# A change to a kernel

A Trainium2 kernel in Tile for eight cores. Each change is traced through the code before it is run; then its result is given, and at the end why.

## The inputs

From the reference program:

~~~python
kernel_name = 'mk_recurrent_d1_jaxref_r2_92911a'
~~~

The reference program's inputs, by name, type and shape, before any split over the cores:

~~~text
L0_attn_x: bfloat16 [4, 1024, 1024]
L0_attn_Wq: bfloat16 [1024, 1024]
L0_attn_Wk: bfloat16 [256, 1024]
L0_attn_Wv: bfloat16 [256, 1024]
L0_attn_Wo: bfloat16 [1024, 1024]
L0_ffn_in_gamma: bfloat16 [1024]
L0_ffn_in_beta: bfloat16 [1024]
L0_ffn_agg_w: bfloat16 [1024, 1024]
L0_ffn_agg_b: bfloat16 [1024]
L0_ffn_pn_gamma: bfloat16 [1024]
L0_ffn_pn_beta: bfloat16 [1024]
L0_ffn_d1_w: bfloat16 [1024, 4096]
L0_ffn_d1_b: bfloat16 [4096]
L0_ffn_d2_w: bfloat16 [4096, 1024]
L0_ffn_d2_b: bfloat16 [1024]
L0_ffn_bc_w: bfloat16 [1024, 1024]
L0_ffn_bc_b: bfloat16 [1024]
L0_ffn_gate_w: bfloat16 [1024, 1024]
L0_ffn_gate_b: bfloat16 [1024]
L0_ffn_out_gamma: bfloat16 [1024]
L0_ffn_out_beta: bfloat16 [1024]
~~~

## The kernel

This version passes the check below. Parts that the changes do not touch are left out, as marked.

~~~python
import numpy as np
import concourse.bass as bass
import concourse.tile as tile
from concourse import bass_isa, mybir
from concourse.masks import make_identity
from concourse.libnrt import (
    PhysicalAddress,
    get_dma_mask_from_physical,
    logical_to_physical_core_id,
)
F32 = mybir.dt.float32
BF16 = mybir.dt.bfloat16
AF = mybir.ActivationFunctionType
OP = mybir.AluOpType
# ... lines 15 to 38 left out
def route(arm, rank):
    lg = arm.logical
    dst = logical_to_physical_core_id(lg - lg % 8 + rank, arm.node_id_4, trn_type="TRN2")
# ... lines 42 to 52 left out
def kernel(tc, ins, outs):
# ... lines 54 to 59 left out
    V, S, G, T, SP = nc.vector, nc.scalar, nc.gpsimd, nc.tensor, nc.sync
# ... lines 61 to 65 left out
    with ExitStack() as es:
        pool = lambda name, bufs=1: es.enter_context(tc.sbuf_pool(name=name, bufs=bufs))
        const, work = pool("const"), pool("work", 2)
# ... lines 69 to 88 left out
        xt = const.tile([128, 8, 1024], BF16, name="xt", tag="xt")
        xv = x.rearrange("(t p) c -> p t c", p=128)
        wq_n = const.tile([128, 4, 1024], BF16, name="wq_n", tag="natA")
        wk_n = const.tile([128, 1024], BF16, name="wk_n")
        wv_n = const.tile([128, 1024], BF16, name="wv_n")
# ... lines 94 to 102 left out
        bet = const.tile([128, 512], BF16, name="bet")
        rowv = lambda a: a.rearrange("(o f) -> o f", o=1)
        held = []
        def ld(o, in_):
            d = SP.dma_start(out=o, in_=in_)
            if held:
                tc.add_manual_dep(d.ins, held[0].ins.name, mybir.DependencyInfo(mybir.DependencyClass.Sync, mybir.DependencyReason.DATA), reason="keep the DMA queues short for the send")
            return d
        def load(o, in_, n):
            step = 8 // n
            for k in range(0, 8, step):
                ld(o[:, k : k + step], in_[:, k : k + step])
        def ld_x(t):
            ld(xt[:, t, :], xv[:, t, :])
        xr8 = const.tile([8, 128], BF16, name="xr8")
# ... lines 118 to 131 stand in the diff
                ld(d2[:, o, :], kp(i["d2_w"])[:, o, :])
            for t in range(4, 8):
                ld_x(t)
        def loads3():
            load(gw[:], kp(i["gate_w"]), 4)
            load(bw[:], kp(i["bc_w"]), 4)
            ld(gb[:], rowv(i["gate_b"]))
            ld(bcb[:], rowv(i["bc_b"]))
            for t in range(0, 8, 2):
                ld(xh[:, t : t + 2, :], xv[:, t : t + 2, bass.ds(h * 512, 512)])
            ld(gam[:], rowv(i["out_gamma"]).broadcast_to([128, 512]))
            ld(bet[:], rowv(i["out_beta"]).broadcast_to([128, 512]))
            wov = i["Wo"].rearrange("(o p) c -> p o c", p=128)
            for o in range(0, 4, 2):
                ld(wo_n[:, o : o + 2, 0, :], wov[:, o : o + 2, bass.ds(h * 512, 512)])
                ld(wo_n[:, o : o + 2, 1, :], wov[:, o : o + 2, bass.ds(512 - h * 512, 512)])
# ... lines 148 to 151 left out
        at = {}
        for nm in ["in_gamma", "in_beta", "agg_b", "pn_gamma", "pn_beta", "d1_b", "d2_b"]:
            n = i[nm].shape[0] // 128
            S.dma_start(out=prm[0][row : row + n, :] if row < 20 else prm[1][row - 20 : row - 20 + n, :], in_=i[nm].rearrange("(k p) -> k p", p=128))
# ... lines 156 to 162 left out
        ident = const.tile([128, 128], BF16, name="ident")
# ... lines 164 to 170 left out
        G.affine_select(out=m_band0[:], in_=m_band0[:], pattern=[[-1, 128]], compare_op=OP.is_gt, fill=0.0, base=0, channel_multiplier=1)
        G.memset(m_band0[0:4, :], 1.0)
        def ps_s(shape, dt, name):
            return pp.tile(shape, dt, tag="S", bufs=2, name=name)
        def ps_acc(shape, dt, name):
            return pp.tile(shape, dt, tag="acc", bufs=2, name=name)
        def ps_mm(shape, dt, name):
            return pp.tile(shape, dt, tag="mm", bufs=1, name=name)
        alt = {"on": True, "k": 0}
        def ps_b(shape, dt, name):
            alt["k"] ^= 1
            if alt["k"] and (alt["on"] or not chain):
                return (ps_ch if not chain else ps_acc)(shape, dt, name)
            return ps_mm(shape, dt, name)
        def ps_ch(shape, dt, name):
            return pp.tile(shape, dt, tag="ch", bufs=1, name=name)
        prmT = const.tile([128, 48], F32, name="prmT")
        def params(k):
            n = (20, 28)[k]
            ptp = ps_s([128, n], BF16, "ptp")
            T.transpose(ptp[:], prm[k][:, :], ident[0:n, 0:n])
            V.tensor_copy(out=prmT[:, 20 * k : 20 * k + n], in_=ptp[:])
        P = lambda nm: prmT[:, at[nm][0] : at[nm][0] + at[nm][1]]
        perblk = lambda a, n: a.rearrange("p (k o) -> p k o", o=1).broadcast_to([128, a.shape[1], n])
        xnT = const.tile([128, 8, 1024], BF16, name="xnT")
# ... lines 196 to 208 stand in the diff
                if t:
                    tc.add_manual_dep(bn.ins, first_ops[0].ins.name, mybir.DependencyInfo(mybir.DependencyClass.NoSync, mybir.DependencyReason.DATA), reason="the chain's start goes first")
# ... lines 211 to 227 stand in the diff
        woT = const.tile([128, 2, 4, 512], BF16, name="woT")
        th2 = const.tile([128, 2, 8, 4], F32, name="th2")
        th = th2[:, 0]
        def chain_ln(t2, n, dst, eps, twice=False):
            V.tensor_tensor(out=t2[:, 1], in0=t2[:, 0], in1=t2[:, 0], op=OP.mult)
            ps = ps_ch([128, 16 * n], F32, "cps")
            T.matmul(ps[:], lhsT=inv_n[:], rhs=t2.rearrange("p a k b -> p (a k b)"), start=True, stop=True)
            sm = work.tile([128, 2, n], F32, name=f"sm_{n}")
            V.tensor_reduce(out=sm[:], in_=ps[:].rearrange("p (a k b) -> p a b k", a=2, k=8), axis=AX.X, op=OP.add)
            m2 = work.tile([128, n], F32, name=f"m2_{n}")
            V.tensor_tensor(out=m2[:], in0=sm[:, 0], in1=sm[:, 0], op=OP.mult)
            if twice:
                V.tensor_tensor(out=m2[:], in0=sm[:, 1], in1=m2[:], op=OP.subtract)
                V.tensor_scalar(out=m2[:], in0=m2[:], scalar1=1.0 + eps[1], scalar2=eps[0] * eps[1], op0=OP.mult, op1=OP.add)
            else:
                V.scalar_tensor_tensor(out=m2[:], in0=sm[:, 1], scalar=eps, in1=m2[:], op0=OP.add, op1=OP.subtract)
            G.tensor_tensor(out=m2[:], in0=m2[:], in1=nh[:, 0:n], op=OP.pow)
            V.tensor_tensor(out=dst, in0=t2[:, 0], in1=sm[:, 0].rearrange("p (o b) -> p o b", o=1).broadcast_to([128, 8, n]), op=OP.subtract)
            return m2
        chain = []
        def stage(gap, cost):
            return lambda f: chain.append((gap, cost, f))
        def stats_mm(t2, n):
            V.tensor_tensor(out=t2[:, 1], in0=t2[:, 0], in1=t2[:, 0], op=OP.mult)
            ps = ps_ch([128, 16 * n], F32, "cps")
            T.matmul(ps[:], lhsT=inv_n[:], rhs=t2.rearrange("p a k b -> p (a k b)"), start=True, stop=True)
            sm = work.tile([128, 2, n], F32, name=f"sm_{n}")
            V.tensor_reduce(out=sm[:], in_=ps[:].rearrange("p (a k b) -> p a b k", a=2, k=8), axis=AX.X, op=OP.add)
            m2 = work.tile([128, n], F32, name=f"m2_{n}")
# ... lines 257 to 260 left out
        xz = const.tile([128, 8, 1], F32, name="xz")
        xln = const.tile([128, 8, 1], BF16, name="xln")
        identf = const.tile([128, 128], F32, name="identf")
        G.tensor_copy(out=identf[:], in_=ident[:])
# ... lines 265 to 289 left out
        def _():
# ... lines 291 to 293 left out
            inc = cc.remote_dma_broadcast_einops(r_agg[:], atb[:], remote_sem=s_agg, repeat="R p f -> S p R f")
# ... lines 295 to 300 left out
        @stage(4.5, 0.3)
        def _():
            tps = ps_ch([128, 8, 4], F32, "thp")
            for r in range(8):
                T.matmul(tps[:, r, :], lhsT=r_agg[:, r, :], rhs=ident[0:4, 0:4], start=True, stop=True)
            V.tensor_copy(
                out=th.rearrange("p (h m) b -> p h m b", h=2),
                in_=tps[:].rearrange("p (b h) m -> p h m b", h=2),
            )
        def chain_step(step):
            tz = work.tile([128, 8, 4], F32, name="tzc")
            tT = work.tile([128, 8, 4], BF16, name="tT")
            rstd = []
            @stage(1.2, 0.25)
            def _():
                sm, m2 = stats_mm(th2[:], 4)
                V.tensor_tensor(out=tz[:], in0=th, in1=bcol(sm[:, 0], 8), op=OP.subtract)
                V.tensor_tensor(out=tT[:], in0=tz[:], in1=perblk(P("pn_gamma"), 4), op=OP.mult)
                V.scalar_tensor_tensor(out=m2[:], in0=sm[:, 1], scalar=1e-6, in1=m2[:], op0=OP.add, op1=OP.subtract)
                G.tensor_tensor(out=m2[:], in0=m2[:], in1=nh[:, 0:4], op=OP.pow)
# ... lines 321 to 327 stand in the diff
                    for m in range(4):
                        for k in range(8):
                            T.matmul(fps[:, m : m + 1], lhsT=d1[:, k, m * 128 : m * 128 + 128], rhs=pnb[:, k : k + 1], start=k == 0, stop=k == 7)
                    V.tensor_tensor(out=d1b[:], in0=fps[:], in1=P("d1_b"), op=OP.add)
            hg = work.tile([128, 4, 4], BF16, name="hg")
            @stage(1.6, 0.8)
            def _():
                hps = ps_ch([128, 4, 4], F32, "hps")
                for m in range(4):
                    for k in range(8):
                        T.matmul(hps[:, m, :], lhsT=d1[:, k, m * 128 : m * 128 + 128], rhs=tT[:, k, :], start=k == 0, stop=k == 7)
                hs = work.tile([128, 4, 4], F32, name="hs")
                V.tensor_tensor(out=hs[:], in0=hps[:], in1=bcol(rstd[0][:], 4), op=OP.mult)
                V.tensor_tensor(out=hs[:], in0=hs[:], in1=perblk(d1b[:], 4), op=OP.add)
                S.activation(out=hg[:], in_=hs[:], func=AF.Gelu)
            ob = work.tile([32, 128], BF16, name="ob")
            o32 = work.tile([128, 32], BF16, name="o32")
            @stage(2.5, 0.8)
            def _():
                ops = ps_ch([128, 8, 4], F32, "ops")
                for n in range(8):
                    for m in range(4):
                        T.matmul(ops[:, n, :], lhsT=d2[:, m, n * 128 : n * 128 + 128], rhs=hg[:, m, :], start=m == 0, stop=m == 3)
                V.tensor_copy(out=o32[:], in_=ops[:].rearrange("p n b -> p (n b)"))
            @stage(0.5, 0.1)
            def _():
                tp2 = ps_ch([32, 128], BF16, "tp2")
                T.transpose(tp2[:], o32[:], ident[:])
                V.tensor_copy(out=ob[:], in_=tp2[:])
                inc = cc.remote_dma_broadcast_einops(r_d2[step][:], ob[:], remote_sem=s_d2[step], repeat="R p f -> S p R f")
                if step == 0:
                    held[:] = [cc.last_trigger]
                    loads3()
                    held[:] = []
                cc.wait_inc(s_d2[step], inc, acquire=[r_d2[step][:]])
            @stage(4.3, 0.3)
            def _():
                rps = ps_ch([128, 8, 4], F32, "rps")
                for r in range(8):
                    T.matmul(rps[:].rearrange("p n b -> p (n b)"), lhsT=r_d2[step][:, r, :], rhs=ident[0:32, 0:32], start=r == 0, stop=r == 7)
                V.tensor_tensor(out=th, in0=rps[:], in1=th, op=OP.add)
        for step in range(4):
            chain_step(step)
        BCh = const.tile([128, 512], BF16, name="BCh")
        @stage(1.3, 2.4)
        def _():
            tsel = const.tile([128, 8, 4], F32, name="tsel")
            V.tensor_tensor(out=tsel[:], in0=th, in1=sel[:].rearrange("p (o b) -> p o b", o=1).broadcast_to([128, 8, 4]), op=OP.mult)
            town = const.tile([128, 8], F32, name="town")
            V.tensor_reduce(out=town[:], in_=tsel[:], axis=AX.X, op=OP.add)
# ... lines 378 to 380 left out
            for k in range(8):
                T.matmul(bps[:], lhsT=trep[:, k, :], rhs=bw[:, k, :], start=k == 0, stop=False)
            T.matmul(bps[:], lhsT=ones_b[:], rhs=bcb[:], start=False, stop=True)
            V.tensor_scalar(out=BCh[:], in0=bps[:], scalar1=0.5, scalar2=None, op0=OP.mult)
            clock["bc"] = True
# ... lines 386 to 388 left out
        G.memset(va[:], 1.0)
        vs = const.tile([128, 2, 65], BF16, name="vs")
        G.memset(vs[:], 0.0)
# ... lines 392 to 401 left out
        def proj_k(c):
            return parts(
                lambda: ps_b([128, 512], F32, "kps"),
                [lambda ps, k=k: T.matmul(ps[:], lhsT=wkT[:, k, :], rhs=xnT[:, k, c * 512 : c * 512 + 512], start=k == 0, stop=k == 7) for k in range(8)],
                lambda ps: S.copy(out=kT[:, c * 512 : c * 512 + 512], in_=ps[:]), 0.27)
        def proj_v(c):
            def mm(ps, t):
                for k in range(8):
                    T.matmul(ps[:, t], lhsT=xnT[:, k, (c * 4 + t) * 128 : (c * 4 + t) * 128 + 128], rhs=wvT[:, k, :], start=k == 0, stop=k == 7)
            def done(ps):
                S.copy(out=va[:, c * 4 : c * 4 + 4, :, 0:64], in_=ps[:])
                if c == 0:
                    G.tensor_copy(out=vs[0:4], in_=va[0:4, 0])
            return parts(lambda: ps_b([128, 4, 2, 64], F32, "vps"), [lambda ps, t=t: mm(ps, t) for t in range(4)], done, 0.5)
        def proj_q(c, o):
            return parts(
                lambda: ps_b([128, 512], F32, "qps"),
                [lambda ps, k=k: T.matmul(ps[:], lhsT=wqT[:, k, o, :, :].rearrange("p a d -> p (a d)"), rhs=xnT[:, k, c * 512 : c * 512 + 512], start=k == 0, stop=k == 7) for k in range(8)],
                lambda ps: (evac if c == 0 else S.copy)(qT[:, o, c * 512 : c * 512 + 512], ps[:]), 0.27)
        def wq_tr(ob):
            ps = ps_s([128, 8, 128], BF16, "tps")
# ... lines 423 to 429 stand in the diff
        m_band = const.tile([128, 128], BF16, name="m_band")
        G.memset(m_band[:], 1.0)
        G.affine_select(out=m_band[:], in_=m_band[:], pattern=[[-1, 128]], compare_op=OP.is_gt, fill=0.0, base=0, channel_multiplier=1)
        yn = [const.tile([128, len(CH[c]), 4, 128], BF16, name=f"yn{c}") for c in range(NC)]
        yT = [const.tile([128, 4, 128 * len(CH[c])], BF16, name=f"yT{c}") for c in range(NC)]
        rl = const.tile([128, NC, 4, 4], F32, name="rl")
        def attention(c, os):
# ... lines 437 to 439 left out
            for p, o in enumerate(os):
                for kb in range(max(0, ts[0] - 4), ts[-1] + 1):
                    qs = [t for t in ts if kb <= t <= kb + 4]
                    seg.append((kb, qs[0], len(qs), False, o, p if wide else qs[0] - ts[0]))
                qs = [t for t in ts if t >= 5]
                if qs:
                    seg.append((0, qs[0], len(qs), True, o, p if wide else qs[0] - ts[0]))
            seg.sort(key=lambda s: -s[2])
            groups = []
            for s in seg:
                for g in groups:
                    if sum(x[2] for x in g) + s[2] <= 4:
                        g.append(s)
                        break
                else:
                    groups.append([s])
            left = [sum(1 for g in groups for s in g if s[5] <= p < s[5] + s[2]) for p in range(2)]
            st = {"begun": False}
            units = []
            def scores(grp):
                n = sum(s[2] for s in grp) * 128
                sc = ps_s([128, 2, 512], F32, "sc")
                pos = 0
                for kb, t0, nt, sink, o, _ in grp:
                    for e in range(2):
                        T.matmul(sc[:, e, pos : pos + nt * 128], lhsT=kT[e * 64 : e * 64 + 64, kb * 128 : kb * 128 + 128], rhs=qT[e * 64 : e * 64 + 64, o, t0 * 128 : (t0 + nt) * 128], start=True, stop=True)
                    pos += nt * 128
                pt = work.tile([128, 2, 512], BF16, name="pt", bufs=4)
                S.activation(out=pt[:, :, 0:n], in_=sc[:, :, 0:n], func=AF.Exp, scale=0.125)
                def masks():
                    if ("m", id(grp)) in st:
                        return
                    st["m", id(grp)] = True
                    dve(0.4)
                    pos = 0
                    for kb, t0, nt, sink, _, _ in grp:
                        for t in range(t0, t0 + nt):
                            blk = pt[:, :, pos : pos + 128]
                            m = m_diag if t == kb else m_band0 if kb == 0 else m_band
                            if sink or kb < t < kb + 4:
                                pass
                            elif c >= 1:
                                V.tensor_tensor(out=blk, in0=blk, in1=m[:].rearrange("p (o f) -> p o f", o=1).broadcast_to([128, 2, 128]), op=OP.mult)
                            elif t == kb:
                                G.affine_select(out=blk, in_=blk, pattern=[[0, 2], [1, 128]], compare_op=OP.is_ge, fill=0.0, base=0, channel_multiplier=-1)
                            elif t == kb + 4 and kb == 0:
                                G.tensor_tensor(out=blk, in0=blk, in1=m_band0[:].rearrange("p (o f) -> p o f", o=1).broadcast_to([128, 2, 128]), op=OP.mult)
                            elif t == kb + 4:
                                G.affine_select(out=blk, in_=blk, pattern=[[0, 2], [-1, 128]], compare_op=OP.is_gt, fill=0.0, base=0, channel_multiplier=1)
                            pos += 128
                st["f", id(grp)] = masks
                if clock["man"]:
                    after(0.9, masks)
                else:
                    masks()
                st[id(grp)] = pt
            def values(grp, last):
                if not st["begun"]:
                    st["acc"] = ps_acc([128, 2, 2, 65], F32, "acc")
                acc, pt = st["acc"], st[id(grp)]
                st["f", id(grp)]()
                pos = 0
                for kb, t0, nt, sink, _, p in grp:
                    for tt in range(p, p + nt):
                        left[tt] -= 1
                        for e in range(2):
                            rhs = vs[:, e, :] if sink else va[:, kb, e, :]
                            T.matmul(acc[:, tt, e, :], lhsT=pt[:, e, pos : pos + 128], rhs=rhs, start=not st["begun"], stop=left[tt] == 0, skip_group_check=True)
                            st["begun"] = True
                        pos += 128
                def norm():
                    dve(0.43)
                    o = os[0]
                    if wide:
                        r, dst = rl[:, c, o : o + 2, 0:2], yn[c][:, 0, o : o + 2, :]
                    else:
                        r, dst = rl[:, c, o, :].rearrange("p (t e) -> p t e", t=2), yn[c][:, :, o, :]
                    V.reciprocal(out=r, in_=acc[:, :, :, 64])
                    V.tensor_tensor(
                        out=dst.rearrange("p t (e d) -> p t e d", e=2),
                        in0=acc[:, :, :, 0:64],
                        in1=r.rearrange("p t (e x) -> p t e x", x=1).broadcast_to([128, 2, 2, 64]), op=OP.mult)
                if last and clock["man"] and os[-1] < 3:
                    after(0.3, norm)
                elif last:
                    norm()
            for gi, grp in enumerate(groups):
                n = sum(s[2] for s in grp)
                units.append((0.2 + n * 0.08, lambda grp=grp: scores(grp), 0.1 + n * 0.11, lambda grp=grp, last=gi == len(groups) - 1: values(grp, last)))
            return units
        slow = {}
        sl_m = const.tile([128, 512], F32, name="sl_m")
        sl_x = const.tile([128, 512], F32, name="sl_x")
        sl_b = const.tile([128, 128], F32, name="sl_b")
        def safe_rows(ps, c, t, e):
            if not slow:
                slow["s"] = const.tile([128, 6, 512], F32, name="sl_s", tag="d1")
                slow["p"] = const.tile([128, 6, 512], BF16, name="sl_p", tag="d2")
# ... lines 538 to 542 left out
            for j, kb in enumerate(kbs):
                T.matmul(ps[:, j % 2, :], lhsT=kT[hd, kb * 128 : kb * 128 + 128], rhs=qT[hd, :, t * 128 : t * 128 + 128], start=True, stop=True)
                blk = sl_s[:, j, :].rearrange("p (o q) -> p o q", o=4)
                if kb == t - 4 == 0 and j == 0:
                    V.tensor_scalar(out=sl_b[:], in0=m_band0[:], scalar1=1.0, scalar2=-low, op0=OP.subtract, op1=OP.mult)
                    V.tensor_tensor(out=blk, in0=ps[:, j % 2, :].rearrange("p (o q) -> p o q", o=4), in1=sl_b[:].rearrange("p (o q) -> p o q", o=1).broadcast_to([128, 4, 128]), op=OP.add)
                    continue
                V.tensor_copy(out=sl_s[:, j, :], in_=ps[:, j % 2, :])
                if j == 5:
                    G.affine_select(out=blk, in_=blk, pattern=[[0, 4], [0, 128]], compare_op=OP.is_ge, fill=low, base=3, channel_multiplier=-1)
                elif kb == t:
                    G.affine_select(out=blk, in_=blk, pattern=[[0, 4], [1, 128]], compare_op=OP.is_ge, fill=low, base=0, channel_multiplier=-1)
                elif kb == t - 4:
                    G.affine_select(out=blk, in_=blk, pattern=[[0, 4], [-1, 128]], compare_op=OP.is_gt, fill=low, base=0, channel_multiplier=1)
            V.tensor_reduce(out=sl_m[:], in_=sl_s[:, 0:n, :].rearrange("p j f -> p f j"), axis=AX.X, op=OP.max)
            G.partition_all_reduce(sl_x[:], sl_m[:], 128, RED.max)
            V.tensor_tensor(out=sl_s[:, 0:n, :], in0=sl_s[:, 0:n, :], in1=sl_x[:].rearrange("p (j f) -> p j f", j=1).broadcast_to([128, n, 512]), op=OP.subtract)
            S.activation(out=sl_p[:, 0:n, :], in_=sl_s[:, 0:n, :], func=AF.Exp, scale=0.125)
            V.tensor_reduce(out=sl_m[:], in_=sl_p[:, 0:n, :].rearrange("p j f -> p f j"), axis=AX.X, op=OP.add)
            G.partition_all_reduce(sl_x[:], sl_m[:], 128, RED.add)
            V.reciprocal(out=sl_x[:], in_=sl_x[:])
            for j, kb in enumerate(kbs):
                T.matmul(ps[hd, 0, :], lhsT=va[:, kb, e, 0:64], rhs=sl_p[:, j, :], start=j == 0, stop=j == n - 1)
            V.tensor_tensor(out=yT[c][hd, :, (t - CH[c][0]) * 128 : (t - CH[c][0]) * 128 + 128], in0=ps[hd, 0, :].rearrange("p (o q) -> p o q", o=4), in1=sl_x[hd, :].rearrange("p (o q) -> p o q", o=4), op=OP.mult)
# ... lines 567 to 570 left out
        def check_rows(c):
# ... lines 572 to 574 left out
            V.tensor_scalar(out=ok[:, 0], in0=r, scalar1=1e20, scalar2=None, op0=OP.is_le)
            V.scalar_tensor_tensor(out=ok[:, 1], in0=r, scalar=1e-30, in1=ok[:, 0], op0=OP.is_ge, op1=OP.mult)
            V.tensor_reduce(out=okm[:, c : c + 1], in_=ok[:, 1], axis=AX.XY, op=OP.min)
        def check_all(c0):
            ps = (ps_mm if alt["k"] and not chain else ps_ch)([1, 1], F32, "okps")
            T.matmul(ps[:], lhsT=okm[:, c0 : c0 + 1], rhs=inv_n[:, 0:1], start=True, stop=True)
            V.tensor_scalar(out=unsafe[:, c0 : c0 + 1], in0=ps[:], scalar1=0.1249, scalar2=None, op0=OP.is_lt)
        def guard(c):
            bad = nc.values_load(unsafe[0:1, c : c + 1], engines=[ENG.PE, ENG.Activation, ENG.DVE, ENG.Pool] + ([ENG.SP] if waiting else []), min_val=0, max_val=1)
            with tc.If(bad > 0):
                ps = ps_s([128, 2, 512], F32, "slps")
                for t in CH[c]:
                    for e in range(2):
                        safe_rows(ps, c, t, e)
        def y_tr(c):
            nt = len(CH[c])
            ps = ps_s([128, 4, nt, 128], BF16, "yps")
            for o in range(4):
                for t in range(nt):
                    T.transpose(ps[:, o, t, :], yn[c][:, t, o, :], ident[:])
            dve(0.3 * nt)
            V.tensor_copy(out=yT[c][:], in_=ps[:].rearrange("p o t q -> p o (t q)"))
        waiting = []
# ... lines 598 to 607 left out
        uq = const.tile([128, 2, 8, 512], BF16, name="uq", tag="xt")
        u, xq = uq[:, 0], uq[:, 1]
        st2 = const.tile([128, 8, 2], F32, name="st2")
        sg = u
        def gate(t):
            def done(ps):
                S.activation(out=sg[:, t, :], in_=ps[:], func=AF.Tanh, scale=0.5)
                def vec():
                    dve(0.53)
                    V.tensor_scalar(out=sg[:, t, :], in0=sg[:, t, :], scalar1=1.0, scalar2=None, op0=OP.add)
                    V.tensor_scalar(out=xq[:, t, :], in0=xh[:, t, :], scalar1=mr[:, t, 0:1], scalar2=mr[:, t, 1:2], op0=OP.subtract, op1=OP.mult)
                    clock["gates"] += 1
                if clock["man"]:
                    after(0.8, vec)
                else:
                    vec()
            mms = [lambda ps: T.matmul(ps[:], lhsT=ones_b[:], rhs=gb[:], start=True, stop=False)]
            mms += [lambda ps, k=k: T.matmul(ps[:], lhsT=xnT[:, k, t * 128 : t * 128 + 128], rhs=gw[:, k, :], start=False, stop=k == 7) for k in range(8)]
            return parts(lambda: ps_b([128, 512], F32, "gps"), mms, done, 0.27)
        pair = lambda a: a.rearrange("p (o f) -> p o f", o=1).broadcast_to([128, 2, 512])
        def u_a(t):
            ut = u[:, t : t + 2, :]
            V.tensor_tensor(out=ut, in0=ut, in1=pair(BCh[:]), op=OP.mult)
            V.tensor_tensor(out=ut, in0=ut, in1=xq[:, t : t + 2, :], op=OP.add)
        def u_b(t):
            st = work.tile([128, 6], F32, name="st6")
            V.bn_stats(out=st[:], in_=u[:, t, :])
            V.bn_aggr(out=st2[:, t, :], in_=st[:])
        def stats(c):
            s2 = slice(4 * c, 4 * c + 4)
            for arm in tc.SwitchCoreId([ENG.Pool]):
                pa, mask = route(arm, (arm.logical % 8) ^ 1)
                cc.remote_dma(r_st[c][:], st2[:, s2, :], remote_sem=s_st[c], pid=pa.pnc, routing_id=pa.rid, dma_engine_mask=mask)
        def stats_in(c):
# ... lines 642 to 644 left out
            V.tensor_tensor(out=mu[:, s2], in0=own[:, :, 0], in1=oth[:, :, 0], op=OP.add)
            V.tensor_scalar(out=mu[:, s2], in0=mu[:, s2], scalar1=-0.5, scalar2=None, op0=OP.mult)
            V.tensor_tensor(out=df[:, s2], in0=own[:, :, 0], in1=oth[:, :, 0], op=OP.subtract)
            V.tensor_tensor(out=df[:, s2], in0=df[:, s2], in1=df[:, s2], op=OP.mult)
            V.tensor_tensor(out=rs[:, s2], in0=own[:, :, 1], in1=oth[:, :, 1], op=OP.add)
            V.tensor_scalar(out=rs[:, s2], in0=rs[:, s2], scalar1=0.5, scalar2=1e-6, op0=OP.mult, op1=OP.add)
            V.scalar_tensor_tensor(out=rs[:, s2], in0=df[:, s2], scalar=0.25, in1=rs[:, s2], op0=OP.mult, op1=OP.add)
            G.tensor_tensor(out=rs[:, s2], in0=rs[:, s2], in1=nh[:, 0:4], op=OP.pow)
            G.tensor_tensor(out=mu[:, s2], in0=mu[:, s2], in1=rs[:, s2], op=OP.mult)
# ... lines 654 to 656 left out
        g_tz = {}
        def g_a(t):
            for tt in (t, t + 1):
                V.tensor_scalar(out=u[:, tt, :], in0=u[:, tt, :], scalar1=rs[:, tt : tt + 1], scalar2=mu[:, tt : tt + 1], op0=OP.mult, op1=OP.add)
            ut = u[:, t : t + 2, :]
            V.tensor_tensor(out=ut, in0=ut, in1=pair(gam[:]), op=OP.mult)
        def g_b(t):
            ut = u[:, t : t + 2, :]
            V.tensor_tensor(out=ut, in0=ut, in1=pair(bet[:]), op=OP.add)
            def act():
                g_tz[t] = work.tile([128, 2, 512], BF16, name="tz", bufs=2)
                S.activation(out=g_tz[t][:], in_=ut, func=AF.Tanh)
                slack.insert(0, (clock["t"] + 1.4, 0.94, lambda: g_c(t)))
            after(clock["dv"] - clock["t"] + 0.15, act)
        def g_c(t):
            g_done.add(t)
            ut = u[:, t : t + 2, :]
            V.tensor_scalar(out=g_tz[t][:], in0=g_tz[t][:], scalar1=1.0, scalar2=None, op0=OP.add)
            V.tensor_tensor(out=ut, in0=g_tz[t][:], in1=ut, op=OP.mult)
        osb = const.tile([128, 8, 512], BF16, name="outsb", tag="natB")
        wo_p = const.tile([128, 4, 2, 4, 2, 64], BF16, name="wo_p", tag="natA")
        def wo_copy(ob):
            G.tensor_copy(out=wo_p[:, ob], in_=wo_n[:, ob].rearrange("p s (a o d) -> p s o a d", a=2, d=64))
        def wo_tr(ob):
            ps = ps_b([128, 2, 4, 128], BF16, "wops")
            for s in range(2):
                for o in range(4):
                    T.transpose(ps[:, s, o, :], wo_p[:, ob, s, o, :, :].rearrange("p a d -> p (a d)"), ident[:])
            S.copy(out=woT[:, :, :, ob * 128 : ob * 128 + 128], in_=ps[:])
        def out_proj(t):
            c = chunk[t]
            tt = t - CH[c][0]
            def done(ps):
                dve(0.94)
                V.tensor_tensor(out=u[:, t, :], in0=ps[:], in1=u[:, t, :], op=OP.mult)
                V.tensor_tensor(out=osb[:, t, :], in0=u[:, t, :], in1=xh[:, t, :], op=OP.add)
                pend.append((clock["t"] + 2.5, lambda: send_out(t)))
            def alloc():
                while t - t % 2 not in g_done:
                    (slack or later).pop(0)[-1]()
                return ps_b([128, 512], F32, "sps")
            mms = [
                lambda ps, s=s, o=o: T.matmul(ps[:], lhsT=(yT if s == 0 else yo)[c][:, o, tt * 128 : tt * 128 + 128], rhs=woT[:, s, o, :], start=s == 0 and o == 0, stop=s == 1 and o == 3)
# ... lines 700 to 707 left out
        def send_arm(arm, t, hold):
            rows = slice(t * 128, t * 128 + 128)
            src = osb[:, t, :]
            dst = lambda ap, b, h: ap[b, rows, h * 512 : h * 512 + 512]
            r = arm.logical % 8
            if r:
                pa, mask = route(arm, 0)
                cc.remote_dma(dst(gat, r // 2, r % 2), src, remote_sem=s_out[t], local_sem=sent_out, pid=pa.pnc, routing_id=pa.rid, dma_engine_mask=pick(mask, 8))
# ... lines 716 to 723 left out
        def send_out(t):
            hold = t in (0, 2, 4) or clock["hold"]
            for arm in tc.SwitchCoreId([ENG.Pool, ENG.SP]):
                send_arm(arm, t, hold)
            if hold:
                waiting.append(t)
        COST = {}
        clock = {"t": 0.0, "chain": 0.0, "bc": False, "n": 0, "gates": 0, "u": 0, "dv": 0.0, "man": False, "hold": False}
        pend, later, g_done = [], [], set()
        slack = []
        def dve(cost):
            clock["dv"] = max(clock["dv"], clock["t"]) + cost
        def fill():
            while clock["dv"] <= clock["t"] + 0.2:
                k = next((k for k, q in enumerate(slack) if q[0] <= clock["t"]), None)
                if k is None:
                    return
                _, cost, f = slack.pop(k)
                dve(cost)
                f()
        def end_half(half):
            stats(half)
            def arrive():
# ... lines 747 to 754 stand in the diff
            slack.append((clock["t"], 0.68, lambda: u_b(2 * k)))
            def last():
                u_b(2 * k + 1)
                if k % 2:
                    after(clock["dv"] - clock["t"] + 0.1, lambda: end_half(k // 2))
            slack.append((clock["t"], 0.68, last))
        def after(dt, f):
            at_ = clock["t"] + dt
            k = len(later)
            while k and later[k - 1][0] > at_:
                k -= 1
            later.insert(k, (at_, f))
        def step_chain(most=99):
            while chain and most and clock["chain"] + chain[0][0] <= clock["t"] + 0.35:
                most -= 1
                gap, cost, f = chain.pop(0)
                f()
                clock["t"] += cost
                clock["chain"] = clock["t"]
        manual = ExitStack()
        def run(cost, f, *a):
            step_chain()
            if clock["bc"] and not clock["man"]:
                clock["man"] = True
                manual.enter_context(tc.manual_schedule(engines={ENG.DVE, ENG.Activation}))
            while clock["bc"] and 2 * clock["u"] + 2 <= clock["gates"]:
                push_u(clock["u"])
                clock["u"] += 1
            for q in (later, pend):
                while q and q[0][0] <= clock["t"]:
                    q.pop(0)[1]()
            if clock["man"]:
                fill()
            f(*a)
            clock["t"] += COST.get(clock["n"], cost)
            clock["n"] += 1
# ... lines 791 to 799 left out
        def mix(c, work_, carry=(), hold=True, pad=0.0):
            seq, late = [], list(carry)
            for cs, fs, cv, fv in A(c):
                seq.append((cs, fs))
                late.append((cv, fv))
                if len(late) > 2:
                    seq.append(late.pop(0))
            cv, fv = late[-1]
            def last():
                fv()
                check_rows(c)
                marked.add(c)
            late[-1] = (cv, last)
            if not hold:
                seq, late = seq + late, []
            total, work_total = sum(q[0] for q in seq), pad + sum(w[0] for ws in work_ for w in ws)
            state = {"done": 0.0}
            def attend():
                q = seq.pop(0)
                run(*q)
                state["done"] += q[0]
            spent = 0.0
            for ws in work_:
                for j, w in enumerate(ws):
                    if w[1] in (y_tr, check_all) and w[2] not in marked:
                        while w[2] not in marked:
                            attend()
                        for _ in range(2):
                            attend()
                    run(*w)
                    spent += w[0]
                    ahead = 0.2 if j == len(ws) - 1 else -0.3
                    while seq and state["done"] < total * spent / work_total + ahead:
                        attend()
            while seq:
                attend()
            return late
        A = lambda c: [u_ for os in (((0,), (1,), (2,), (3,)) if len(CH[c]) == 2 else ((0, 1), (2, 3))) for u_ in attention(c, os)]
        wtr = lambda w_n, dst: (0.9, w_tr, lambda k: w_n[:, k * 128 : k * 128 + 128], dst[:])
        def runs(units):
            for w in units:
                run(*w)
        flat = lambda ls: [w for l in ls for w in l]
        with tc.manual_schedule(engines={ENG.PE}):
            for k in range(4):
                clock["t"] = clock["chain"] + chain[0][0]
# ... lines 846 to 878 stand in the diff
                held_ = mix(2, [one(0.1, check_all, 1), one(0.6, y_tr, 1), outs_[0], q1[3]] + send(1) + [outs_[1], outs_[2]], held_)
                held_ = mix(3, [one(0.1, check_all, 2), one(0.6, y_tr, 2), outs_[3][:2]] + send(2) + [outs_[3][2:], outs_[4]], held_)
                mix(4, [one(0.1, check_all, 3), one(0.4, y_tr, 3), outs_[5][:1]] + send(3) + [outs_[5][1:]], held_, False, 2.0)
                run(*outs_[6][0])
                run(*outs_[6][1])
                run(0.1, check_all, 4)
                run(0.4, y_tr, 4)
                run(0.0, flush, True)
                run(*outs_[6][2])
                run(0.5, guard, 4)
                run(0.0, y_send, 4)
                flush()
                runs(outs_[7])
                flush()
                manual.close()
~~~

## The check

Each version is built for the chip and then run in the instruction-level simulator with its race detector on. The run must end, and the outputs must be finite and agree with the reference within bounds. A version can fail by a data race, a semaphore race, a deadlock, NaN or inf, wrong values, a read of memory that it has not written, or a refusal by the build. The simulator fills memory that was never written with NaN and refuses most reads of bytes that still belong to an earlier tile. Tile gives a tile its slot at its first write; tiles of one tag take their slots in the order in which the code first writes them, while other ready work may be reordered; a deadlock over slots is found when the kernel is built.

## Change 1, to the kernel above

~~~diff
--- before.py
+++ after.py
@@ -118,14 +118,17 @@
         ld(xr8[:], x[1023, :].rearrange("(k p) -> k p", p=128))
         ld_x(0)
         load(aw[:], kp(i["agg_w"]), 4)
+        wqv = i["Wq"].rearrange("(o p) c -> p o c", p=128)
+        ld_wq = lambda o: ld(wq_n[:, o, :], wqv[:, o, :])
         ld_x(1)
         ld(wk_n[:], i["Wk"])
+        ld_wq(0)
         ld_x(2)
+        ld_wq(1)
         ld_x(3)
         ld(wv_n[:], i["Wv"])
-        wqv = i["Wq"].rearrange("(o p) c -> p o c", p=128)
-        for o in range(4):
-            ld(wq_n[:, o, :], wqv[:, o, :])
+        ld_wq(2)
+        ld_wq(3)
         def loads2():
             load(d1[:], kp(i["d1_w"]), 4)
             for o in range(4):
@@ -196,13 +199,14 @@
         mr = const.tile([128, 8, 2], F32, name="mr")
         flip = [0]
         first_ops = []
-        def evac(o, in_):
+        def evac(out, in_):
             flip[0] ^= 1
             if flip[0]:
-                V.tensor_copy(out=o, in_=in_)
+                V.tensor_copy(out=out, in_=in_)
             else:
-                S.copy(out=o, in_=in_)
-        def ln_tile(t):
+                S.copy(out=out, in_=in_)
+        xn_t = {}
+        def ln_pre(t):
             st = work.tile([128, 2, 6], F32, name="st")
             for k in range(2):
                 bn = V.bn_stats(out=st[:, k, :], in_=xt[:, t, k * 512 : k * 512 + 512])
@@ -211,17 +215,18 @@
             V.bn_aggr(out=mr[:, t, :], in_=st[:])
             V.tensor_scalar(out=mr[:, t, 1:2], in0=mr[:, t, 1:2], scalar1=1e-5, scalar2=None, op0=OP.add)
             G.tensor_tensor(out=mr[:, t, 1:2], in0=mr[:, t, 1:2], in1=nh[:, 0:1], op=OP.pow)
-            xn_t = work.tile([128, 1024], BF16, name="xn_t")
-            V.tensor_scalar(out=xn_t[:], in0=xt[:, t, :], scalar1=mr[:, t, 0:1], scalar2=mr[:, t, 1:2], op0=OP.subtract, op1=OP.mult)
+            xn_t[t] = work.tile([128, 1024], BF16, name="xn_t", bufs=3)
+            V.tensor_scalar(out=xn_t[t][:], in0=xt[:, t, :], scalar1=mr[:, t, 0:1], scalar2=mr[:, t, 1:2], op0=OP.subtract, op1=OP.mult)
+        def ln_tile(t):
             ps = ps_s([128, 8, 128], BF16, "tps")
             for k in range(8):
-                T.transpose(ps[:, k, :], xn_t[:, k * 128 : k * 128 + 128], ident[:])
-            S.copy(out=xnT[:, :, t * 128 : t * 128 + 128], in_=ps[:])
+                T.transpose(ps[:, k, :], xn_t[t][:, k * 128 : k * 128 + 128], ident[:])
+            (S.copy if t < 4 else evac)(out=xnT[:, :, t * 128 : t * 128 + 128], in_=ps[:])
         def w_tr(src, dst):
             ps = ps_s([128, 8, 128], BF16, "tps")
             for k in range(8):
                 T.transpose(ps[:, k, :], src(k), ident[:])
-            evac(dst, ps[:])
+            S.copy(out=dst, in_=ps[:])
         wkT = const.tile([128, 8, 128], BF16, name="wkT")
         wvT = const.tile([128, 8, 128], BF16, name="wvT")
         wqT = const.tile([128, 8, 4, 2, 64], BF16, name="wqT")
@@ -321,7 +326,7 @@
                 V.tensor_tensor(out=th, in0=th, in1=perblk(P("d2_b"), 4), op=OP.add)
                 rstd.append(m2)
             if step == 0:
-                @stage(0.3, 0.8)
+                @stage(1.5, 0.8)
                 def _():
                     V.tensor_copy(out=pnb[:], in_=P("pn_beta"))
                     fps = ps_s([128, 4], F32, "fps")
@@ -423,7 +428,7 @@
             for k in range(8):
                 T.transpose(ps[:, k, :], wq_n[:, ob, k * 128 : k * 128 + 128], ident[:])
             o0, half = (2 * ob) % 4, ob // 2
-            evac(wqT[:, :, o0 : o0 + 2, half, :], ps[:].rearrange("p k (a d) -> p k a d", a=2))
+            S.copy(out=wqT[:, :, o0 : o0 + 2, half, :], in_=ps[:].rearrange("p k (a d) -> p k a d", a=2))
         m_diag = const.tile([128, 128], BF16, name="m_diag")
         G.memset(m_diag[:], 1.0)
         G.affine_select(out=m_diag[:], in_=m_diag[:], pattern=[[1, 128]], compare_op=OP.is_ge, fill=0.0, base=0, channel_multiplier=-1)
@@ -747,8 +752,10 @@
                 dve(0.6)
                 stats_in(half)
                 for t in (4 * half, 4 * half + 2):
-                    slack.append((clock["t"] + 2.2, 1.25, lambda t=t: g_a(t)))
-                    slack.append((clock["t"] + 2.2, 0.6, lambda t=t: g_b(t)))
+                    def first_(t=t):
+                        g_a(t)
+                        slack.append((clock["dv"] - 0.2, 0.6, lambda: g_b(t)))
+                    slack.append((clock["t"] + 2.2, 1.25, first_))
             after(clock["dv"] - clock["t"] + 3.5, arrive)
         def push_u(k):
             slack.append((clock["t"], 1.2, lambda: u_a(2 * k)))
@@ -846,33 +853,42 @@
                 step_chain(1)
                 if k == 1:
                     params(1)
+                    ln_pre(0)
                     ln_tile(0)
-            clock["t"] += 1.0
-            run(1.0, ln_tile, 1)
-            run(*wtr(wk_n, wkT))
-            run(1.0, ln_tile, 2)
-            run(1.0, ln_tile, 3)
-            run(*wtr(wv_n, wvT))
+            for t in range(1, 4):
+                ln_pre(t)
+            run(0.9, *wtr(wk_n, wkT)[1:])
+            run(0.9, wq_tr, 0)
+            run(0.9, ln_tile, 1)
+            run(0.9, wq_tr, 1)
+            run(0.9, ln_tile, 2)
+            run(0.9, *wtr(wv_n, wvT)[1:])
+            run(0.9, ln_tile, 3)
+            run(0.9, wq_tr, 2)
+            run(0.9, wq_tr, 3)
             runs(proj_k(0))
             runs(proj_v(0))
-            for ob in range(4):
-                run(0.7, wq_tr, ob)
+            for t in range(4, 7):
+                ln_pre(t)
             for o in range(4):
                 runs(proj_q(0, o))
+                run(0.6, ln_tile, 4 + o)
+                if o == 0:
+                    ln_pre(7)
             alt["on"] = False
-            first = [[(0.7, ln_tile, t)] for t in range(4, 8)] + [proj_k(1), proj_v(1)]
+            first = [proj_k(1), proj_v(1)]
             q1 = [proj_q(1, o) for o in range(4)]
             gates = [gate(t) for t in range(8)]
             outs_ = [out_proj(t) for t in range(8)]
             one = lambda c, f, *a: [(c, f) + a]
             wt = [one(0.8, wo_tr, ob) for ob in range(4)]
             run(0.0, halve)
-            held_ = mix(0, first + gates[0:1])
+            held_ = mix(0, first + gates[0:3])
             for ob in range(4):
                 run(0.0, wo_copy, ob)
             with tc.manual_schedule(engines={ENG.Pool, ENG.SP}):
                 send = lambda c: [one(0.0, flush, True), one(0.5, guard, c), one(0.0, y_send, c)]
-                held_ = mix(1, gates[1:2] + [one(0.6, y_tr, 0)] + gates[2:3] + [one(0.1, check_all, 0)] + gates[3:4] + send(0) + gates[4:8] + [wt[0], q1[0], wt[1], q1[1], wt[2], q1[2], wt[3]], held_)
+                held_ = mix(1, [one(0.6, y_tr, 0)] + gates[3:4] + [one(0.1, check_all, 0)] + gates[4:5] + send(0) + gates[5:8] + [wt[0], q1[0], wt[1], q1[1], wt[2], q1[2], wt[3]], held_)
                 while chain:
                     clock["t"] = max(clock["t"], clock["chain"] + chain[0][0])
                     step_chain()
~~~

### Trace

1. Hunks in order.
   - Loads: the four `wq_n` loads (tag natA) are spread between the `xt` loads on the SP queue.
   - `evac` renames its arguments. `ln_tile` splits into `ln_pre` (DVE, Pool; fills the dict `xn_t`, work pool, bufs 2 to 3) and `ln_tile` (PE transposes on PSUM tag S, then a copy to `xnT`).
   - `w_tr` and `wq_tr` copy out with `S.copy` only; `ln_tile` uses `evac` for t >= 4.
   - The `fps` stage gap goes from 0.3 to 1.5.
   - `g_b` is queued from `first_` after `g_a`.
   - Main sequence: weight transposes interleave with `ln_tile`, tiles 4 to 7 move before `mix(0)`, gates 1 and 2 move into `mix(0)`, gate 4 moves before `send(0)`.

2. New names. `wqv` and `ld_wq` are defined above `ld_wq(0)`, and `wq_n` above them. All four slices o = 0..3 are loaded once. `wq_tr(0)` to `wq_tr(3)` run far later in code. `wo_p` shares natA, but its first write is `wo_copy`, after `mix(0)`, when all four `wq_tr` are traced. Closed.

3. Do keyword calls match? `evac(out=..., in_=...)` needs the new names, and the definition has them. `proj_q` passes both positionally. `wtr(wk_n, wkT)[1:]` is `(w_tr, lambda, dst)`, so `run(0.9, ...)` gets cost, function and two arguments. Operands: `S.copy` into `wqT[:, :, o0:o0+2, half, :]` is [128,8,2,64] from a matching PSUM view, and the old `evac` already sent alternate ones to ScalarE. The `evac` copy for tiles 4 to 7 reads bf16 PSUM and writes SBUF, on either engine. The Trainium skill's PSUM page allows VectorE to read any dtype at an element-aligned address, and the narrow-write danger concerns PSUM outputs only.

4. Slots of `xn_t` with three buffers. Tiles 0,1,2 take s0,s1,s2. Tile 3 needs s0, freed by `ln_tile(0)`, traced in the k == 1 trip. Tiles 4,5,6 need s1,s2,s0; `ln_tile(1..3)` precede `for t in range(4, 7)`. Tile 7 needs s1, held by tile 4; `if o == 0: ln_pre(7)` follows `ln_tile(4)`. On PE, whose order is manual, every freeing transpose precedes the transposes of the reuser, so no cycle forms. The cost is 1024 x 2 = 2048 bytes more per partition; the full sum cannot be formed from the printed lines.

5. Is `xt[4..7]` written before `ln_pre(4)`? Those loads sit in `loads2`, whose call is not printed. Its triggering chain stage cannot be placed exactly. The next visible facts are that `d1` and `d2` come from the same `loads2` and are read in step 0's chain stages, so its call must precede the `fps` stage in code.
   Clock from zero after the four initial stages, taking the 4.5 stage as next: nine runs of 0.9. At t = 4.5 the `th` stage fires (t 4.8). At 5.7 the statistics stage fires (5.95). At 7.75 `fps` fires, since 5.95 + 1.5 = 7.45. `ln_pre(4)` comes after `proj_v(0)`, later than that. So `loads2` is already traced.

6. Do gates read `gw`, `gb`, `xh` before `loads3`? `loads3` is called in step 0's send stage. `parts` is left out; with one matmul per part, `hps` fires near 10.0, `ops` near 13.4, and the send near 14.7, inside `proj_v(0)`. `mix(0)` starts near 28.6 and its gates follow `proj_k(1)` and `proj_v(1)`. The loads are in place.

7. `uq` takes tag xt. Its first write is the Tanh in `gate(0)`; the last `xt` reader is `ln_pre(7)`, traced before `mix(0)`. No later reader of `xt` is printed, so the slot can be released.

8. Risk: `safe_rows` allocates `sl_s` on tag d1 and `sl_p` on tag d2, inside `guard(0)` in `mix(1)`, while the chain may still hold `d1` and `d2`. If a chain step reading `d2` were traced after `guard(0)`, the slot would wait for a later PE instruction. Where does it fall now?
   - Chain: step 0's `rps` ends near 19.2; step 1 sends near 26.1 and its `rps` ends near 30.6; step 2 sends near 37.9, `rps` 42.4; step 3 `hps` ends near 46, `ops`, the last `d2` reader, is due near 48.3.
   - `mix(0)`: work 2.16 + 2.0 + 3 x 2.43 = 11.45, attention 2.62, chain costs about 2.5, so it ends near 45.
   - `mix(1)`: `y_tr(0)` first pulls six attends, about 2.9, then 0.6; gate 3 and gate 4 add 2.43 each, with chain costs between. `guard(0)` comes near 56.
   - The last `d2` read precedes the guard by several microseconds. In the old order the four gates 0 to 3 preceded the guard; now five do, which outweighs the added 1.2 in the `fps` gap. With another grouping in `parts` the numbers move, so this is an estimate.

9. `y_tr(0)` is now first in `mix(1)`. The carry holds values for o = 2 and o = 3, as chunk 0 has one group of three blocks per o. `attend` runs score, v(o=2), score, v(o=3), which marks chunk 0, then two more. `norm` is immediate while `clock["man"]` is false; otherwise o = 2's is due after 0.3, below the 0.43 cost of its values, so the next `run` traces it. `yn[0]` is complete at the transposes.

10. PSUM tags. `ln_tile` between `proj_q` units uses S, while `proj_q` uses mm or acc and finishes its copy before. `chain` is non-empty there, so ch stays with chain stages. `fps` on S is evacuated in its own stage. Both S buffers keep turning over.

11. `g_b` from `first_`. Can `out_proj`'s `alloc` loop reach `g_c` out of order? Popping slack [first_0, first_2] gives g_a(0), g_a(2), then g_b(0), g_b(2). When slack is empty `later` yields the Tanh, which inserts `g_c` at the front. `g_b(t)` exists only after `g_a(t)`, and `def first_(t=t)` binds each t. In-place updates of `u` keep their order.

12. `evac` calls for tiles 4 to 7 now fall between those of `proj_q(0)`; both targets are SBUF copies, so only engine balance changes. The gap 1.5 leaves `d1b` traced before `hps`, which is the next stage in the list. The dependency of `bn` on `first_ops[0]` applies to t >= 1, still after the four initial chain stages.

13. Weighing: the riskiest new access is the `xn_t` reuse by `ln_pre(7)`, closed by `ln_tile(4)` standing before it under `if o == 0`. What remains open is the d1/d2 slot reuse, whose margin rests on unseen `parts`, and the 2 KiB of extra space. No fault follows from the printed lines, so the forecast is a pass.

Verdict before the run: it passes the check (chance of passing: 83 in 100).

### Result

The version deadlocked.

~~~text
concourse.bass_interp.DeadlockException: Deadlock detected!
Tile sc_3851 (needed by I-3852, InstMatmult from kernel.py::470) is waiting for a slot of tag 'S' of pool 'ps' (bufs=2); all of that tag's slots are held by sc_3297, sc_3319.
Tile tz_3291 (needed by I-3292, InstActivation from kernel.py::673) is waiting for a slot of tag 'tz' (without tag= or offset=, a tile's tag is its name) of pool 'work' (bufs=2); all of that tag's slots are held by tz_3287, tz_3289.
If the tiles on a line above must be live at the same time, raise bufs= for their tag or give some of them another tag.
Core 0, ins I-3303, InstActivation from kernel.py::473 deadlocked waiting for instruction I-3292, InstActivation from kernel.py::673 to start in instruction I-3303
Core 0, ins I-3312, InstTensorTensor from kernel.py::487 deadlocked waiting for instruction I-3303, InstActivation from kernel.py::473 to complete in instruction I-3312
Core 0, ins I-3317, InstTensorScalarPtr from kernel.py::679 deadlocked waiting for instruction I-3292, InstActivation from kernel.py::673 to complete in instruction I-3317
Core 0, ins I-3317, InstTensorScalarPtr from kernel.py::679 deadlocked waiting for instruction I-3312, InstTensorTensor from kernel.py::487 to start in instruction I-3317
Core 0, ins I-3318, InstTensorTensor from kernel.py::680 deadlocked waiting for instruction I-3317, InstTensorScalarPtr from kernel.py::679 to complete in instruction I-3318
Core 0, ins I-3318, InstTensorTensor from kernel.py::680 deadlocked waiting for instruction I-3292, InstActivation from kernel.py::673 to complete in instruction I-3318
Core 0, ins I-3325, InstActivation from kernel.py::473 deadlocked waiting for instruction I-3303, InstActivation from kernel.py::473 to start in instruction I-3325
Core 0, ins I-3842, InstTensorTensor from kernel.py::487 deadlocked waiting for instruction I-3325, InstActivation from kernel.py::473 to complete in instruction I-3842
Core 0, ins I-3842, InstTensorTensor from kernels/tile_
~~~

## Trying a fix

Tanh I-3292 (line 673) needs a third `tz`; `tz_3287` and `tz_3289` hold both slots, so three `act` calls ran back to back. I-3303 follows it on ScalarE, I-3312 needs I-3303, and I-3317, a `g_c` reading I-3292's result, follows I-3312 on VectorE. `act` inserts each `g_c` at slack's front, so the newest comes first. The `sc` line is a consequence; the message ends cut. Likely source: `alloc` drains slack without moving the clock, giving several `act` nearly one due time; one is used, the next `run` traces three. Change 1's late `slack.append` in `first_` likely set this off, putting `g_b` behind other work. Oldest-first order alone leaves the mask I-3312 ahead. A repair can trace the oldest `g_c` before the third allocation; in `act` that costs no space.

~~~diff
--- before.py
+++ after.py
@@ -670,4 +670,8 @@
             V.tensor_tensor(out=ut, in0=ut, in1=pair(bet[:]), op=OP.add)
             def act():
+                live = [k for k in g_tz if k not in g_done]
+                if len(live) >= 2:
+                    dve(0.94)
+                    g_c(live[0])
                 g_tz[t] = work.tile([128, 2, 512], BF16, name="tz", bufs=2)
                 S.activation(out=g_tz[t][:], in_=ut, func=AF.Tanh)
@@ -675,4 +679,6 @@
             after(clock["dv"] - clock["t"] + 0.15, act)
         def g_c(t):
+            if t in g_done:
+                return
             g_done.add(t)
             ut = u[:, t : t + 2, :]
~~~

At most two `tz` tiles are open when `act` allocates, and the release of the reused slot is traced before it, so manual order on ScalarE and VectorE has no edge backwards. The stale slack entry returns at once, so `u` is multiplied once. No buffer is added. The risk is the shifted trace clock: one tile may be charged 0.94 twice, moving later units, and another fault may have been hidden. A pass is likely. Chance of passing: 84 in 100.

The patched version passed the check.

The pass confirms that tracing the oldest `g_c` before a third `tz` is allocated removes the cycle; the patched version was not run on a chip. It does not show which queue bunched the `act` calls, and neither hunk ran alone. It cures the fault and keeps all of change 1, but VectorE may meet that `g_c` sooner than the queue chose. "one tile may be charged 0.94 twice" is too narrow: each `g_c` forced early leaves a stale entry that can be charged again.

## Why change 1 failed

The rule that decides the case: with both engine orders fixed, a third producer of a tag with two slots must not need a release that stands, on the reader's engine, behind work that waits for that producer or for what follows it on its own engine. Here `bufs=2` on `tz` gives the two slots and the manual schedule over DVE and Activation fixes both orders. The mask I-3312 and the newest `g_c`, I-3317, both wait for I-3292 in this way, and the older `g_c` calls stand behind them.

Before the change, `g_a(t)` and `g_b(t)` were queued in pairs, 1.25 + 0.6 = 1.85 apart under `fill`, longer than the 1.4 before a `g_c` falls due. That spacing likely protected the two slots. It holds only where `fill` pops the entries: `alloc` calls no `dve`, so which part of change 1 set off the bunching is inferred and not shown by the messages.

On a chip. The build stops while the instructions are being ordered, so no program exists and nothing reaches a chip.

The trace in hindsight. Step 11 reached the right lines and closed them wrongly. It listed `g_a(0), g_a(2)`, then `g_b(0), g_b(2)`, and noted that `g_c` goes to the front, but asked only whether the arithmetic on `u` kept its order. It followed Tanh and `g_c` alternating, as they do when `alloc` pops them. It did not count the `tz` slots, nor try `while q and q[0][0] <= clock["t"]: q.pop(0)[1]()`, which can fire several acts before any slack entry.

Three due entries on paper would have shown the third Tanh without a slot. Step 4 made this kind of slot count for `xn_t`, and step 13 named that tile as the riskiest. Step 13 was wrong that only the `d1`/`d2` reuse and the 2 KiB remained open, and that no fault follows from the printed lines: the `tz` slots were open too, and the lines that bunch the `act` calls are printed. Step 10's "Both S buffers keep turning over" did not hold for the whole run either, since the stalled Activation queue left both S slots held.

The patched version puts the missing count into `act` itself, so it no longer rests on the trace's clock. Its pass also shows that, in the patched version, neither the `d1`/`d2` reuse of step 8 nor the added `xn_t` space fails the check.

To carry over. When a change reorders work in a hand-kept queue that fixes engine order, count how many producers of each small-`bufs` tag can be issued before their last reader, and check what stands before those readers on their own engine and whether it waits for work behind the producers.
